# A change to a kernel

A Trainium2 kernel in raw Bass. Each change is traced through the code before it is run; then its result is given, and at the end why.

## The inputs

From the reference program:

~~~python
kernel_name = 'mk_flamingo_gated_d4_seqx_r8_8bc4fb'
~~~

The reference program's inputs, by name, type and shape:

~~~text
x: float32 [16, 128, 256]
ctx_2048: float32 [16, 128, 256]
g_xattn: float32 [4]
g_ffn: float32 [4]
L0_xattn_ssm_kernel: float32 [16, 256]
L0_xattn_D: float32 [16]
L0_ffn_router_w: float32 [64, 256]
L0_ffn_gate_up_proj: float32 [64, 128, 256]
L0_ffn_down_proj: float32 [64, 256, 64]
L0_ffn_shared_gate_w: float32 [64, 256]
L0_ffn_shared_up_w: float32 [64, 256]
L0_ffn_shared_down_w: float32 [256, 64]
L0_ffn_shared_expert_gate_w: float32 [1, 256]
L1_xattn_Wq: float32 [256, 256]
L1_xattn_Wk: float32 [256, 256]
L1_xattn_Wv: float32 [256, 256]
L1_ffn_router_w: float32 [256, 8]
L1_ffn_w1: float32 [8, 256, 1024]
L1_ffn_w2: float32 [8, 512, 256]
L1_ffn_w_gate: float32 [256, 1024]
L1_ffn_w_up: float32 [256, 1024]
L1_ffn_w_down: float32 [1024, 256]
L2_xattn_Wq: float32 [256, 256]
L2_xattn_bq: float32 [256]
L2_xattn_Wkv: float32 [256, 512]
L2_xattn_bkv: float32 [512]
L2_xattn_Wp: float32 [256, 256]
L2_xattn_bp: float32 [256]
L2_ffn_W1: float32 [1024, 256]
L2_ffn_b1: float32 [1024]
L2_ffn_W2: float32 [256, 1024]
L2_ffn_b2: float32 [256]
L2_ffn_s_act1: float32 [1]
L2_ffn_s_act2: float32 [1]
L3_ffn_w1: float32 [1024, 256]
L3_ffn_w2: float32 [256, 1024]
~~~

## The kernel

This version passes the check below. Parts that the changes do not touch are left out, as marked.

~~~python
from contextlib import ExitStack, contextmanager
import numpy as np
import concourse.bass as bass
from concourse import mybir
F32 = mybir.dt.float32
F16 = mybir.dt.float16
BF16 = mybir.dt.bfloat16
ALU = mybir.AluOpType
ACT = mybir.ActivationFunctionType
AXX = mybir.AxisListType.X
P = 128
NB = 16
D = 256
KT = D // P
T = NB * P
# ... lines 16 to 18 left out
def make_shared(nc, ctx, g_xattn, g_ffn):
    sh = Shared()
    def sb(n, shape, dt=F32):
        return ctx.enter_context(nc.sbuf_tensor(n, shape, dt))
    sh.X = sb("X", [P, NB, D])
    sh.H = sb("H", [P, NB, D])
    sh.gates = sb("gates", [P, 8])
    graw = sb("graw", [P, 8])
    sh.eps = sb("eps", [P, 1])
    sh.ident = sb("ident", [P, P])
    sh.ident16 = sb("ident16", [P, P], BF16)
    sh.identh = sb("identh", [P, P], F16)
    s_load = sh.s_load = nc.alloc_semaphore(name="setup_load")
    s_ident = nc.alloc_semaphore(name="setup_ident")
# ... lines 33 to 50 left out
    sh.graw = graw
# ... lines 52 to 56 left out
class Layernorm:
    def __init__(self, nc, ctx, sh, name):
        self.nc, self.sh = nc, sh
# ... lines 60 to 63 left out
        self.std = ctx.enter_context(nc.sbuf_tensor(name + "_std", [P, NB], F32))
        self.rstd = ctx.enter_context(nc.sbuf_tensor(name + "_rstd", [P, NB], F32))
# ... lines 66 to 94 left out
def long_convolution(nc, sh, x, ctx_flip, ctxT_flip, ssm_pad, ssm_D):
    NH, HD = 16, 8
    W = D + P
    HG = 2
    NG = NH // HG
    NP = NG // 2
    CG = 32 // HD
# ... lines 102 to 109 left out
        def sb(n, shape, dt=F32):
            return ctx.enter_context(nc.sbuf_tensor("conv_" + n, shape, dt))
# ... lines 112 to 129 left out
        rows = nc.dram_tensor("conv_rows", [4, NB, P, D], F16, kind="Internal").ap()
# ... lines 131 to 190 left out
                def queries(c):
                    act.wait_ge(s_shift, c + 1)
                    for t in range(c * Q, c * Q + Q):
                        nc.scalar.activation(sh.H[:, t, :], sh.X[:, t, :], ACT.Identity, bias=shift[:, t:t + 1],
                                             scale=rstd[:, t:t + 1]).then_inc(s_norm, 1)
                    act.wait_ge(s_norm, c * Q + Q)
                    nc.scalar.activation(parts[:, 0, quarter(c), :], sh.H[:, quarter(c), :], ACT.Copy).then_inc(s_qhi, 1)
                def values(b):
                    if b % Q == 0:
                        act.wait_ge(s_vt[b // Q], 16)
                    if b >= 2:
                        act.wait_ge(s_Y, (b - 1) * NP)
                    for mt in range(KT):
                        flat = vpad[:, b % 2, mt, :, :].rearrange("p h c -> p (h c)")
                        dst = bass.AP(flat.tensor, flat.offset, [flat.ap[0], [P + HD, NH], [1, HD]])
                        nc.scalar.activation(dst, vt[:, b, mt, :].rearrange("p (h j) -> p h j", j=HD), ACT.Copy).then_inc(s_vpad, 1)
# ... lines 207 to 311 left out
                def scores(k):
                    b, g = divmod(k, NG)
                    if g == 0:
                        pe.wait_ge(s_stack[b % 2], 192 * (b // 2 + 1))
                    if k >= NS:
                        pe.wait_ge(s_c if by_pool[k - NS] else s_Ad, counted(k - NS))
                    for first, last_column in ((0, P), (P, D)):
                        for i in range(HG):
                            at = slice(i * 32, i * 32 + R)
                            col = 0 if first == 0 else D
                            last = nc.tensor.matmul(S[:, k % NS, i, col:col + D - first], kst[at, b % 2, g % 2, g // 2, first:last_column],
                                                    qst[at, b % 2, g % 2, g // 2, first:D], start=True, stop=True, skip_group_check=True)
                    last.then_inc(s_S, 1)
                def values(q):
                    b, p = divmod(q, NP)
                    if p == 0:
                        pe.wait_ge(s_vpad, 2 * b + 2)
                        if b >= 2:
                            pe.wait_ge(s_res, b - 1)
                    for k in (2 * q, 2 * q + 1):
                        pe.wait_ge(s_Ap if by_pool[k] else s_Ad, counted(k))
                    for mt in range(KT):
                        for cg in range(4):
                            k, h = 2 * q + cg % 2, cg * CG + p
                            at = slice(cg * 32, cg * 32 + 32)
                            a = A[:, k % NA, cg // 2, :]
                            last = nc.tensor.matmul(Y[at, b % 2, mt * P:D], vpad[:, b % 2, mt, h, at], a[:, mt * D:D + mt * P],
                                                    start=mt == 0 and p == 0, stop=mt == 1 and p == NP - 1, skip_group_check=True)
                    last.then_inc(s_Y, 1)
# ... lines 341 to 351 left out
    def __init__(self, nc, ctx, sh, name, norm=None):
        self.nc, self.sh, self.norm = nc, sh, norm
# ... lines 354 to 371 left out
        nc, sh = self.nc, self.sh
# ... lines 373 to 388 left out
        nc, sh = self.nc, self.sh
# ... lines 390 to 423 left out
class NormTransposed:
# ... lines 425 to 428 left out
    def __init__(self, nc, ctx, sh, name):
        self.nc, self.sh = nc, sh
# ... lines 431 to 434 left out
        self.std, self.rstd, self.shift = (ctx.enter_context(nc.sbuf_tensor(f"{name}_{x}", [P, NB], F32)) for x in ("std", "rstd", "shift"))
# ... lines 436 to 443 left out
        nc, sh = self.nc, self.sh
# ... lines 445 to 471 left out
        nc, sh = self.nc, self.sh
# ... lines 473 to 533 left out
        self.experts, self.top, self.tiles, self.rows, self.chunk = experts, top, tiles, rows, chunk
# ... lines 535 to 537 left out
class ExpertWeights:
    FIRST = 3
    def __init__(self, nc, ctx, sh, m, w, name):
        self.nc, self.sh, self.m, self.w = nc, sh, m, w
        self.n = m.tiles // m.chunk
        self.s_load = [nc.alloc_semaphore(name=f"{name}_load{i}") for i in range(self.n)]
        self.s_hi, self.s_lo = (nc.alloc_semaphore(name=f"{name}_{x}") for x in ("hi", "lo"))
        sh.W = ctx.enter_context(nc.sbuf_tensor(name, [P, m.tiles + 2 * m.chunk, 2, TW], F16))
# ... lines 546 to 573 left out
def route(nc, sh, m, hT, load, router, weights_T, name):
    NE = m.experts
    NR = 65 if m is MOE0 else NE
    NL = NE + 8
    with ExitStack() as ctx:
        def sb(n, shape, dt=F32):
            return ctx.enter_context(nc.sbuf_tensor(f"{name}_{n}", shape, dt))
# ... lines 581 to 681 left out
def experts(nc, sh, m, load, weights_T, gate, name):
    CT = 512
# ... lines 684 to 686 left out
    with ExitStack() as ctx:
        def sb(n, shape, dt=F32):
            return ctx.enter_context(nc.sbuf_tensor(f"{name}_{n}", shape, dt))
# ... lines 690 to 697 left out
        G = ctx.enter_context(nc.psum_tensor(name + "_G", [P, 2, CT], F32))
        U = ctx.enter_context(nc.psum_tensor(name + "_U", [P, 2, CT], F32))
        O = ctx.enter_context(nc.psum_tensor(name + "_O", [P, CT // P, D], F32))
        s_wb, s_G, s_U, s_sg, s_t1, s_a, s_hi, s_lo, s_O = map(sems2, ("wb", "G", "U", "sg", "t1", "a", "hi", "lo", "O"))
        s_res = nc.alloc_semaphore(name=name + "_res")
# ... lines 703 to 721 left out
        with nc.Block() as block:
# ... lines 723 to 783 left out
            def _(pe):
# ... lines 785 to 805 left out
                def chunk(c, weights):
                    up(c, 0, 0, c * uses[0])
                    pe.wait_ge(s_res, c + 1)
                    for bank in range(2):
                        nc.tensor.matmul(O[:, 2 * bank:2 * bank + 2, :], zero[:, 0:P], zero[:, :], start=True, stop=False,
                                         skip_group_check=True)
# ... lines 812 to 828 left out
class LoadSplit:
    def __init__(self, nc, ctx, items, name):
        self.nc, self.items = nc, items
        self.s_load = [nc.alloc_semaphore(name=f"{name}_load{i}") for i in range(len(items))]
        self.s_hi = nc.alloc_semaphore(name=name + "_hi")
# ... lines 834 to 847 left out
def rms_attention(nc, sh, ctxT, weights, gate, clear):
    NH, HD = 32, 8
    SLOT = 32
    GH = P // SLOT
    NG = NH // GH
    HALF = NG // 2
    NR = 4
# ... lines 855 to 858 left out
    with ExitStack() as ctx:
        def sb(n, shape, dt=F32, where=ctx):
            return where.enter_context(nc.sbuf_tensor("rms_" + n, shape, dt))
# ... lines 862 to 867 left out
        vx = sb("vx", [P, 2, NH, SLOT])
        nothing = sb("nothing", [P, clear.shape[1]], F16)
# ... lines 870 to 884 left out
        with ExitStack() as inner:
# ... lines 886 to 928 left out
            with nc.Block() as block:
# ... lines 930 to 956 left out
                def _(act):
# ... lines 958 to 966 left out
                    for t in range(NB):
# ... lines 968 to 976 left out
                        if t % QT == 1 and t > QT:
                            c = t // QT - 1
                            act.wait_ge(s_ss, (c + 1) * QT)
                            nc.scalar.activation(root[:, c * QT:(c + 1) * QT, :], ss[:, c * QT:(c + 1) * QT, :], ACT.Sqrt, bias=eps6[:, 0:1],
                                                 scale=1.0 / HD).then_inc(s_root, 1)
                    act.wait_ge(s_ss, NB)
                    nc.scalar.activation(root[:, NB - QT:NB, :], ss[:, NB - QT:NB, :], ACT.Sqrt, bias=eps6[:, 0:1],
                                         scale=1.0 / HD).then_inc(s_root, 1)
                @block.vector
                def _(dve):
                    def queries(t):
                        dve.wait_ge(s_Q, t + 1)
                        nc.vector.tensor_copy(qkv[:, t, 0, :, :].rearrange("p h d -> p (h d)"), Qp[:, t % RING, 0:D]).then_inc(s_q, 1)
# ... lines 990 to 1014 left out
        qT = sb("qT", [P, 2, NG, P], F16)
        kT = sb("kT", [P, 2, NG, P], F16)
        E = sb("E", [P, NR, 2, HALF, P])
        oT = sb("oT", [P, 2, HALF, P])
        inv = sb("inv", [P, 2, NH // 2])
        on = sb("on", [P, 2, NH // 2, HD])
        TT = ctx.enter_context(nc.psum_tensor("rms_TT", [P, NG, P], F16))
        S = ctx.enter_context(nc.psum_tensor("rms_S", [P, 2, 2, HALF, P], F32))
        O = ctx.enter_context(nc.psum_tensor("rms_O", [P, 2, HALF, P], F32))
        B = ctx.enter_context(nc.psum_tensor("rms_B", [P, HALF, GH, SLOT], F32))
        s_TQ, s_TK, s_qT, s_kT, s_S, s_E, s_O, s_oT, s_B, s_inv, s_on, s_res = map(sem, (
            "TQ", "TK", "qT", "kT", "S", "E", "O", "oT", "B", "inv", "on", "res"))
        ROUNDS = NB * NR
        with nc.Block() as block:
# ... lines 1029 to 1036 left out
            def _(pe):
# ... lines 1038 to 1046 left out
                def keys_turned(t):
                    pe.wait_ge(s_qT, t + 1)
                    turn(t, ks, s_TK)
                def scores(n):
                    t, r = divmod(n, NR)
                    if r == 0:
                        pe.wait_ge(s_kT, t + 1)
                    if n >= 2:
                        pe.wait_ge(s_E, n - 1)
                    for i in range(HALF):
                        for jj in range(2):
                            g, j = r // 2 * HALF + i, r % 2 * 2 + jj
                            last = nc.tensor.matmul(S[:, n % 2, jj, i, :], kT[j * SLOT:(j + 1) * SLOT, t % 2, g, :],
                                                    qT[j * SLOT:(j + 1) * SLOT, t % 2, g, :], start=True, stop=True,
                                                    skip_group_check=True)
                    last.then_inc(s_S, 1)
                def values(t, half):
                    if half == 0:
                        pe.wait_ge(s_vx, t + 1)
                    pe.wait_ge(s_E, t * NR + half * 2 + 2)
                    if t:
                        pe.wait_ge(s_oT, 2 * (t - 1) + half + 1)
                    for i in range(HALF):
                        for j in range(GH):
                            at = slice(j * SLOT, (j + 1) * SLOT)
                            last = nc.tensor.matmul(O[at, half, i, :], vx[:, t % 2, (half * HALF + i) * GH + j, :], E[:, half * 2 + j // 2, j % 2, i, :],
                                                    start=True, stop=True, skip_group_check=True)
                    last.then_inc(s_O, 1)
# ... lines 1075 to 1105 left out
            def _(act):
                def queries(t):
                    act.wait_ge(s_TQ, t + 1)
                    if t >= 2:
                        act.wait_ge(s_S, (t - 1) * NR)
                    nc.scalar.activation(qT[:, t % 2, :, :], TT[:, :, :], ACT.Copy).then_inc(s_qT, 1)
                def exponentials(n):
                    t, r = divmod(n, NR)
                    act.wait_ge(s_S, n + 1)
                    if t and r % 2 == 0:
                        act.wait_ge(s_O, 2 * (t - 1) + r // 2 + 1)
                    nc.scalar.activation(E[:, r, :, :, :], S[:, n % 2, :, :, :], ACT.Exp, scale=float(HD) ** -0.5).then_inc(s_E, 1)
# ... lines 1118 to 1163 left out
def sparse_mixture(nc, sh, w, router, xs_rows, ys_rows, gate, name):
    NE, NT, NS = 8, 40, 8
    CT = 512
# ... lines 1167 to 1170 left out
    with ExitStack() as ctx:
        def sb(n, shape, dt=F32):
            return ctx.enter_context(nc.sbuf_tensor(f"{name}_{n}", shape, dt))
# ... lines 1174 to 1193 left out
        sums = sb("sums", [P, 8, NB])
        wj = sb("wj", [P, 2, NB])
        slot = sb("slot", [P, 2, NB], mybir.dt.uint32)
        per = sb("per", [P, 4, NE])
        lower = sb("lower", [P, NE, NE])
        before = sb("before", [P, NE, NE])
# ... lines 1200 to 1212 left out
        O = ctx.enter_context(nc.psum_tensor(name + "_O", [P, 4, D], F32))
# ... lines 1214 to 1240 left out
        with nc.Block() as block:
# ... lines 1242 to 1260 left out
            def _(pool):
# ... lines 1262 to 1264 left out
                nc.gpsimd.affine_select(out=tri[:, :], in_=ones[:, :], compare_op=ALU.is_gt, fill=0.0,
                                        base=0, pattern=[[1, P]], channel_multiplier=-1).then_inc(s_const, 1)
                nc.gpsimd.affine_select(out=lower[:, :, :], in_=lower[:, :, :], compare_op=ALU.is_gt, fill=0.0,
                                        base=0, pattern=[[1, NE], [-1, NE]], channel_multiplier=0).then_inc(s_const, 1)
# ... lines 1269 to 1331 left out
            def _(dve):
# ... lines 1333 to 1423 left out
                done = 0
                for i in range(UNITS):
# ... lines 1426 to 1444 left out
                    if i >= LAST + 4:
                        for k in range(done, min(done + 3, 2 * NB)):
                            combine(k)
                        done = min(done + 3, 2 * NB)
# ... lines 1449 to 1454 left out
            def _(pe):
# ... lines 1456 to 1472 left out
                def positions():
                    pe.wait_ge(s_M, 1)
                    pe.wait_ge(s_const, 3)
                    nc.tensor.matmul(CP[:, 0:NB * NE], tri[:, :], taken16[:, :, :].rearrange("p t e -> p (t e)"), start=True, stop=False,
                                     skip_group_check=True)
                    for t in range(NB):
                        n = NB - t
                        last = nc.tensor.matmul(CP[:, (t + 1) * NE:(NB + 1) * NE].rearrange("p (n e) -> p n e", e=NE), ones[:, :],
                                                taken16[:, t:t + 1, :].to_broadcast([P, n, NE]), start=False, stop=t == NB - 1,
                                                skip_group_check=True)
# ... lines 1483 to 1492 left out
                def up_slots(i, out, base, first):
                    s, pair = slots(i)
# ... lines 1495 to 1524 left out
                def down_dense(i):
# ... lines 1526 to 1530 left out
                    for sub in range(4):
                        for n, (xp, wp) in enumerate(PRODUCTS):
                            last = nc.tensor.matmul(O[:, sub, :], ap[:, i % 2, xp, sub * P:(sub + 1) * P], W[:, f, wp, 4 * P:TW],
                                                    start=f == 0 and n == 0 and sub % 2 == 0, stop=f == NS - 1 and n == 2,
                                                    skip_group_check=True)
                    return last
                def down_slots(i):
                    s, pair = slots(i)
# ... lines 1539 to 1543 left out
                    for half in range(2):
                        f = owner_of[s] + (NS + 2 * pair + half)
                        for sub in range(2):
                            lo = half * SLOT_TILE + sub * P
                            for n, (xp, wp) in enumerate(PRODUCTS):
                                last = nc.tensor.matmul(O[:, s % 2 * 2 + sub, :], ap[:, i % 2, xp, lo:lo + P], W[:, bass.ds(f, 1), wp, 4 * P:TW],
                                                        start=pair == half == sub == n == 0, stop=pair == 1 and half == 1 and n == 2,
                                                        skip_group_check=True)
# ... lines 1552 to 1571 left out
        self.nc, self.sh, self.ints, self.ready = nc, sh, ints, ready
# ... lines 1573 to 1595 left out
        def sb(n, shape, dt=F32):
            return ctx.enter_context(nc.sbuf_tensor("qf_" + n, shape, dt))
# ... lines 1598 to 1606 left out
        def sb(n, shape, dt=F32):
            return ctx.enter_context(nc.sbuf_tensor("qf_" + n, shape, dt))
# ... lines 1609 to 1661 left out
def quantised_attention(nc, sh, a, gate, next_weights, next_gate):
    NH, HD = 16, 16
    SLOT = 2 * HD
    GH = P // SLOT
    NG = NH // GH
    HALF = T // 2
    KB = HALF // P
    LN255 = float(np.log(255.0))
    with ExitStack() as ctx:
        def sb(n, shape, dt=F32, where=ctx):
            return where.enter_context(nc.sbuf_tensor("qa_" + n, shape, dt))
        def sem(n):
            return nc.alloc_semaphore(name="qa_" + n)
        qT = sb("qT", [P, NG, T], F16)
        kT = sb("kT", [P, NG, T], F16)
# ... lines 1677 to 1874 left out
        bank = lambda m: m % BANKS
# ... lines 1876 to 1887 left out
        sums = sb("sums", [P, NB * NH, QUARTERS])
# ... lines 1889 to 1892 left out
        s_qz, s_q, s_S, s_E, s_mx, s_mm2, s_nb, s_cast, s_V, s_o = map(sem, (
            "qz", "q", "S", "E", "mx", "mm2", "nb", "cast", "V", "o"))
        s_X = [sem(f"X{i}") for i in range(RING)]
        with ExitStack() as pctx:
            S = pctx.enter_context(nc.psum_tensor("qa_S", [P, BANKS, QW], F32))
            O = pctx.enter_context(nc.psum_tensor("qa_O", [P, NH * HD], F32))
            with nc.Block() as block:
                @block.sync
                def _(sp):
                    for u in range(units):
                        sp.wait_ge(s_E, exponentiated[QUARTERS * (u + 1)])
# ... lines 1904 to 1907 left out
                def _(pool):
# ... lines 1909 to 1911 left out
                    def queries(t, half, j):
                        rows = slice(j * SLOT, (j + 1) * SLOT)
                        nc.gpsimd.tensor_copy(qb[rows, half, j, :, :],
                                              qT[rows, half * 2:half * 2 + 2, t * P:(t + 1) * P]).then_inc(s_q, 1)
                        pool.wait_ge(s_q, (t * 2 + half) * GH + j + 1)
# ... lines 1917 to 1934 left out
                def _(pe):
                    def scores(m):
                        u, q = divmod(m, QUARTERS)
                        t, h = divmod(u, NH)
                        g, j = h // GH, h % GH
                        if h % 8 == 0 and q == 0:
                            pe.wait_ge(s_q, t * 2 * GH + (h // 8 + 1) * GH)
                        if m >= BANKS:
                            pe.wait_ge(s_E, exponentiated[m - BANKS + 1])
                        nc.tensor.matmul(S[:, bank(m), :], qb[:, g // 2, j, g % 2, :], kT[:, g, q * QW:(q + 1) * QW],
                                         start=True, stop=True).then_inc(s_S, 1)
                    def values(u):
                        t, h = divmod(u, NH)
                        pe.wait_ge(s_cast, u + 1)
                        if h == 0 and t >= 1:
                            pe.wait_ge(s_o, t)
                        for b in range(NB):
                            last = nc.tensor.matmul(O[:, h * HD:(h + 1) * HD], pT[:, u % RING, b, :],
                                                    V[:, b, h * HD:(h + 1) * HD], start=b == 0, stop=b == NB - 1)
                        last.then_inc(s_V, 1)
# ... lines 1955 to 1965 left out
                def _(act):
                    act.wait_ge(s_qz, 1)
                    for u in range(units):
# ... lines 1969 to 1972 left out
                        for k, (q, n) in enumerate(runs(u)):
                            b = bank(QUARTERS * u + q)
                            nc.scalar.activation(e8[:, u % RING, q * QW:(q + n) * QW], S[:, b:b + n, :].rearrange("p b c -> p (b c)"), ACT.Exp,
                                                 bias=nb[:, u % 2:u % 2 + 1], scale=sq[:, t, h:h + 1],
                                                 accum_out=sums[:, u, k:k + 1]).then_inc(s_E, 1)
                @block.vector
                def _(dve):
                    def maxima(u):
                        t, h = divmod(u, NH)
                        i, m = u % 2, QUARTERS * u
                        for q in range(QUARTERS):
                            dve.wait_ge(s_S, m + q + 1)
                            nc.vector.reduce_max(mx[:, i, q:q + 1], S[:, bank(m + q), :], axis=AXX).then_inc(s_mx, 1)
                        dve.wait_ge(s_mx, m + QUARTERS)
                        nc.vector.reduce_max(mm[:, i:i + 1], mx[:, i, :], axis=AXX).then_inc(s_mm2, 1)
                        dve.wait_ge(s_mm2, u + 1)
                        nc.vector.tensor_scalar(nb[:, i:i + 1], mm[:, i:i + 1], neg_sq[:, t, h:h + 1], LN255,
                                                ALU.mult, ALU.add).then_inc(s_nb, 1)
                    def output(t):
                        dve.wait_ge(s_V, t * NH + NH)
                        nc.vector.tensor_copy(sh.H[:, t, :], O[:, :]).then_inc(s_o, 1)
# ... lines 1994 to 1999 left out
def scaled_projection(nc, sh, sums, wp, gate, heads):
    PAIRS = NB // 2
    with ExitStack() as ctx:
        def sb(n, shape, dt=F32):
            return ctx.enter_context(nc.sbuf_tensor("qa_" + n, shape, dt))
# ... lines 2005 to 2015 left out
        with nc.Block() as block:
# ... lines 2017 to 2028 left out
            def _(dve):
# ... lines 2030 to 2036 left out
                nc.vector.reduce_sum(tot[:, :], sums[:, :, :], axis=AXX).then_inc(s_tot, 1)
# ... lines 2038 to 2073 left out
def chain_on(eng, s, start=0):
    done = [start]
    def chained(ins):
        done[0] += 1
        ins.then_inc(s, 1)
        eng.wait_ge(s, done[0])
    return chained
def quantised_ffn(nc, sh, weights):
# ... lines 2082 to 2084 left out
    CT = Q * P
    RING = 3
    w1, w2, b1, b2, c = weights.w1, weights.w2, weights.b1, weights.b2, weights.c
    with ExitStack() as ctx:
        def sb(n, shape, dt=F32):
            return ctx.enter_context(nc.sbuf_tensor("qf_" + n, shape, dt))
# ... lines 2091 to 2094 left out
        std, rstd, scale, shift = (sb(x, [P, NB]) for x in ("std", "rstd", "scale", "shift"))
# ... lines 2096 to 2103 left out
        O = ctx.enter_context(nc.psum_tensor("qf_O", [P, 2, Q, D], F32))
        (s_ones, s_stats, s_mv, s_std, s_rstd, s_scale, s_shift, s_norm, s_Z, s_ints, s_TI, s_hT, s_H, s_r, s_z, s_hq, s_D, s_O, s_res) = map(sem, (
# ... lines 2106 to 2108 left out
        with nc.Block() as block:
# ... lines 2110 to 2113 left out
            def _(pe):
# ... lines 2115 to 2136 left out
                def down(n):
                    q, f = divmod(n, NF)
                    pe.wait_ge(s_hq, n + 1)
                    for i in range(Q):
                        last = nc.tensor.matmul(O[:, q % 2, i, :], hq[:, n % 4, i * P:(i + 1) * P], w2[:, f * D:(f + 1) * D],
                                                start=False, stop=f == NF - 1, skip_group_check=True)
                    last.then_inc(s_D, 1)
                    if f == NF - 1:
                        pe.wait_ge(s_D, n + 1)
                        pe.sem_inc(s_O, 1)
# ... lines 2147 to 2151 left out
                for n in range(NQ * NF):
                    q, f = divmod(n, NF)
# ... lines 2154 to 2161 left out
            def _(act):
# ... lines 2163 to 2165 left out
                def normalise(t):
                    act.wait_ge(s_shift, t // Q + 1)
                    nc.scalar.activation(sh.H[:, t, :], sh.X[:, t, :], ACT.Identity, bias=shift[:, t:t + 1], scale=scale[:, t:t + 1]).then_inc(s_norm, 1)
# ... lines 2169 to 2172 left out
                def relu(n):
# ... lines 2174 to 2177 left out
                    nc.scalar.activation(r[:, n % RING, :], Hp[:, n % RING, :], ACT.Relu, bias=b1[:, f:f + 1], scale=c[:, 4:5]).then_inc(s_r, 1)
# ... lines 2179 to 2184 left out
                for n in range(NQ * NF):
                    q, f = divmod(n, NF)
# ... lines 2187 to 2192 left out
            def _(dve):
# ... lines 2194 to 2199 left out
                def scales(q):
# ... lines 2201 to 2203 left out
                    nc.vector.tensor_scalar(scale[:, quarter(q)], rstd[:, quarter(q)], weights.rsa[:, 0:1], None, ALU.mult).then_inc(s_scale, 1)
                    dve.wait_ge(s_scale, q + 1)
                    nc.vector.scalar_tensor_tensor(out=shift[:, quarter(q)], in0=mv[:, quarter(q), 0], scalar=-1.0, in1=scale[:, quarter(q)],
# ... lines 2207 to 2219 left out
                def output(q):
                    dve.wait_ge(s_O, q + 1)
                    for pair in range(2):
                        xs = sh.X[:, q * Q + 2 * pair:q * Q + 2 * pair + 2, :]
                        nc.vector.scalar_tensor_tensor(out=xs, in0=O[:, q % 2, 2 * pair:2 * pair + 2, :], scalar=c[:, 5:6], in1=xs, op0=ALU.mult,
# ... lines 2225 to 2234 left out
                for n in range(NQ * NF):
                    q, f = divmod(n, NF)
# ... lines 2237 to 2242 left out
class TernaryWeights:
# ... lines 2244 to 2251 left out
        def sb(n, shape, dt=F32):
            return ctx.enter_context(nc.sbuf_tensor("tf_" + n, shape, dt))
# ... lines 2254 to 2284 left out
    def first_scales(self, dve):
        nc, chained = self.nc, self.chained
        dve.wait_ge(self.s_f1, 16)
        chained(nc.vector.tensor_reduce(out=self.s1[:, :], in_=self.f1[:, :, :], axis=AXX, op=ALU.add, apply_absolute_value=True))
# ... lines 2289 to 2304 left out
    def second_scales(self, dve):
        nc, chained = self.nc, self.chained
        dve.wait_ge(self.s_f2, 16)
        chained(nc.vector.tensor_reduce(out=self.s2[:, :], in_=self.f2[:, :, :], axis=AXX, op=ALU.add, apply_absolute_value=True))
# ... lines 2309 to 2320 left out
def causal_attention(nc, sh, a, gate, next_weights):
    NH, HD = 16, 16
    SLOT = 64
    PARTS = 3 * HD
    NG = NH // 2
    HALF = NG // 2
    CW = 32
# ... lines 2328 to 2333 stand in the diff
            return ctx.enter_context(nc.sbuf_tensor("ca_" + n, shape, dt))
# ... lines 2335 to 2342 stand in the diff
        rstd = sb("rstd", [P, NB])
        shift = sb("shift", [P, NB])
        qs = sb("qs", [P, 4, NH, SLOT], F16)
        ks = sb("ks", [P, 2, NH, SLOT], F16)
        vx = sb("vx", [P, 4, NH, CW])
        qT = sb("qT", [P, 2, NG, P], F16)
# ... lines 2349 to 2360 stand in the diff
        B = ctx.enter_context(nc.psum_tensor("ca_B", [P, CG, CG, CW], F32))
        s_cx = [sem(f"cx{c}") for c in range(NB // Q)]
        (s_set, s_mask, s_mask16, s_stats, s_mv, s_std, s_rstd, s_shift, s_norm, s_qhi, s_qlo, s_khi, s_klo, s_vx, s_TQ, s_TK, s_T2, s_qT, s_kT, s_q2,
         s_S1, s_max, s_neg, s_ST, s_E, s_O, s_oT, s_B, s_inv, s_on, s_res) = map(sem, (
             "set", "mask", "mask16", "stats", "mv", "std", "rstd", "shift", "norm", "qhi", "qlo", "khi", "klo", "vx", "TQ", "TK", "T2", "qT", "kT",
             "q2", "S1", "max", "neg", "ST", "E", "O", "oT", "B", "inv", "on", "res"))
        next_weights.prepare(ctx)
        def quarter(c):
            return slice(c * Q, (c + 1) * Q)
        with nc.Block() as block:
# ... lines 2371 to 2377 left out
            def _(pool):
                nc.gpsimd.memset(maskf[:, :, :, :], 0.0).then_inc(s_set, 1)
                nc.gpsimd.memset(qs[:, :, :, :], 0.0).then_inc(s_set, 1)
                nc.gpsimd.memset(ks[:, :, :, :], 0.0).then_inc(s_set, 1)
# ... lines 2382 to 2390 stand in the diff
                    q = sh.H[:, t, :].rearrange("p (h d) -> p h d", d=HD)
                    k = cx[:, t, :].rearrange("p (h d) -> p h d", d=HD)
                    pool.wait_ge(s_norm, t + 1)
# ... lines 2394 to 2404 left out
                    for slot in (0, 2):
                        last = nc.gpsimd.tensor_copy(ks[:, t % 2, :, slot * HD:(slot + 1) * HD], k)
                    last.then_inc(s_khi, 1)
# ... lines 2408 to 2414 stand in the diff
                def deviations(c):
                    act.wait_ge(s_mv, (c + 1) * Q)
                    nc.scalar.activation(std[:, quarter(c)], mv[:, quarter(c), 1], ACT.Sqrt, bias=sh.eps[:, 0:1]).then_inc(s_std, 1)
                def normalise(t):
                    act.wait_ge(s_shift, t // Q + 1)
                    nc.scalar.activation(sh.H[:, t, :], sh.X[:, t, :], ACT.Identity, bias=shift[:, t:t + 1], scale=rstd[:, t:t + 1]).then_inc(s_norm, 1)
# ... lines 2421 to 2438 stand in the diff
                        normalise(2 * c)
                        normalise(2 * c + 1)
                act.wait_ge(s_mask, 2)
                nc.scalar.activation(mask[:, :, :, :], maskf[:, :, :, :], ACT.Copy).then_inc(s_mask16, 1)
                normalise(4)
                for t in range(AHEAD):
                    queries(t)
# ... lines 2446 to 2456 stand in the diff
            def _(dve):
                def statistics(c):
                    for t in range(c * Q, (c + 1) * Q):
# ... lines 2460 to 2463 left out
                def scales(c):
                    dve.wait_ge(s_std, c + 1)
                    nc.vector.reciprocal(rstd[:, quarter(c)], std[:, quarter(c)]).then_inc(s_rstd, 1)
# ... lines 2467 to 2486 stand in the diff
                def output(t):
                    heads = B[:, :, :, :].rearrange("p b c s -> p (b c) s")
                    dve.wait_ge(s_B, t + 1)
# ... lines 2490 to 2499 left out
                        scales(c - 1)
                scales(NB // Q - 1)
# ... lines 2502 to 2519 stand in the diff
                        next_weights.first_scales(dve)
                    if t == 2:
# ... lines 2522 to 2534 left out
            def _(pe):
                def turn(out, stack, done):
                    for g in range(NG):
                        last = nc.tensor.transpose(out[:, g, :], stack[:, 2 * g:2 * g + 2, :].rearrange("p h s -> p (h s)"), sh.identh[:, :])
                    last.then_inc(done, 1)
# ... lines 2540 to 2544 left out
                def keys_turned(t):
                    pe.wait_ge(s_klo, t + 1)
                    pe.wait_ge(s_qT, t + 1)
                    turn(TQ, ks[:, t % 2, :, :], s_TK)
                def shifted_turned(t):
                    pe.wait_ge(s_neg, t + 1)
# ... lines 2551 to 2590 stand in the diff
                    if t:
                        pe.wait_ge(s_on, t)
                    for b in range(CG):
                        last = nc.tensor.transpose(B[:, b, :, :].rearrange("p c s -> p (c s)"), oT[:, b, :], sh.ident[:, :])
                    last.then_inc(s_B, 1)
                pe.wait_ge(s_set, 6)
                pe.wait_ge(s_mask16, 1)
                queries_turned(0)
# ... lines 2599 to 2625 stand in the diff
    Q = 4
    NQ = NB // Q
    w1, w2 = weights.w1, weights.w2
    with ExitStack() as ctx:
        def sb(n, shape, dt=F32):
            return ctx.enter_context(nc.sbuf_tensor("tf_" + n, shape, dt))
# ... lines 2632 to 2645 left out
        Hp = ctx.enter_context(nc.psum_tensor("tf_H", [P, 2, F], F32))
        TP = ctx.enter_context(nc.psum_tensor("tf_TP", [P, 2, NF, P], F16))
        TI = ctx.enter_context(nc.psum_tensor("tf_TI", [P, KT, Q, P], F16))
        O = ctx.enter_context(nc.psum_tensor("tf_O", [P, 2, D], F32))
        (s_magic, s_stats, s_mv, s_std, s_rstd, s_shift, s_norm, s_am, s_inv, s_ra, s_Z, s_ints, s_TI, s_hT, s_H, s_g, s_max, s_inv2, s_ra2,
         s_z, s_gi, s_T, s_gT, s_O, s_ga, s_tmp, s_res, s_out) = map(sem, (
             "magic", "stats", "mv", "std", "rstd", "shift", "norm", "am", "inv1", "ra", "Z", "ints", "TI", "hT", "H", "g", "max", "inv2", "ra2",
             "z", "gi", "T", "gT", "O", "ga", "tmp", "res", "out"))
        def quarter(c):
            return slice(c * Q, (c + 1) * Q)
        with nc.Block() as block:
# ... lines 2657 to 2669 left out
            def _(pe):
# ... lines 2671 to 2678 left out
                def hidden(t):
# ... lines 2680 to 2682 left out
                    for half in range(2):
                        for k in range(KT):
                            for part in range(2):
                                last = nc.tensor.matmul(Hp[:, t % 2, half * 512:(half + 1) * 512], sh.hT[:, 0, k, t * P:(t + 1) * P],
                                                        w1[:, part, k, half * 512:(half + 1) * 512], start=k == 0 and part == 0,
# ... lines 2688 to 2696 left out
                def down(t):
# ... lines 2698 to 2700 left out
                    for f in range(NF):
                        last = nc.tensor.matmul(O[:, t % 2, :], gT[:, t % 2, f, :], w2[:, f, :], start=f == 0, stop=f == NF - 1,
                                                skip_group_check=True)
                    last.then_inc(s_O, 1)
# ... lines 2705 to 2716 left out
            def _(act):
# ... lines 2718 to 2720 left out
                def normalise(t):
                    act.wait_ge(s_shift, t // Q + 1)
                    nc.scalar.activation(sh.H[:, t, :], sh.X[:, t, :], ACT.Identity, bias=shift[:, t:t + 1], scale=rstd[:, t:t + 1]).then_inc(s_norm, 1)
# ... lines 2724 to 2727 left out
                def gelu(t):
# ... lines 2729 to 2731 left out
                    nc.scalar.activation(g[:, t % 2, :], Hp[:, t % 2, :], ACT.Gelu_apprx_tanh, scale=inv1[:, t:t + 1]).then_inc(s_g, 1)
# ... lines 2733 to 2737 left out
                def turned(t):
                    act.wait_ge(s_T, t + 1)
                    if t >= 2:
                        act.wait_ge(s_O, t - 1)
# ... lines 2742 to 2762 left out
            def _(dve):
# ... lines 2764 to 2775 left out
                def steps(c):
                    dve.wait_ge(s_norm, (c + 1) * Q)
                    nc.vector.tensor_reduce(out=am[:, quarter(c)], in_=sh.H[:, quarter(c), :], axis=AXX, op=ALU.max,
# ... lines 2779 to 2788 left out
                def rounded(t):
                    dve.wait_ge(s_g, t + 1)
                    nc.vector.tensor_reduce(out=am2[:, t:t + 1], in_=g[:, t % 2, :], axis=AXX, op=ALU.max, apply_absolute_value=True).then_inc(s_max, 1)
                    dve.wait_ge(s_max, t + 1)
# ... lines 2793 to 2800 left out
                def output(t):
                    dve.wait_ge(s_O, t + 1)
# ... lines 2803 to 2805 left out
                    nc.vector.scalar_tensor_tensor(out=tmp[:, t % 2, :].rearrange("q (m p) -> q m p", m=KT),
                                                   in0=O[:, t % 2, :].rearrange("q (m p) -> q m p", m=KT), scalar=ga2[:, t:t + 1],
# ... lines 2808 to 2832 left out
    before = nc.snapshot_sems()
# ... lines 2834 to 2838 left out
        sh = make_shared(nc, ctx, a["g_xattn"], a["g_ffn"])
        with own_semaphores(nc):
            long_convolution(nc, sh, a["x"], a["ctx_flip"], a["ctxT_flip"], a["ssm_pad"], a["ssm_D"])
        sh.hT = ctx.enter_context(nc.sbuf_tensor("hT", [P, 2, KT, T], F16))
# ... lines 2843 to 2874 left out
    return np.concatenate(cols, axis=2).reshape(P, F * TW)
def expert_layouts(n):
    gu = n["L0_ffn_gate_up_proj"]
    I = gu.shape[1] // 2
# ... lines 2879 to 2929 left out
~~~

## The check

Each version is built for the chip and then run in the instruction-level simulator with its race detector on. The run must end, and the outputs must be finite and agree with the reference within bounds. A version can fail by a data race, a semaphore race, a deadlock, NaN or inf, wrong values, a read of memory that it has not written, or a refusal by the build. The simulator fills memory that was never written with NaN and refuses most reads of bytes that still belong to an earlier tile.

## Change 1, to the kernel above

~~~diff
--- before.py
+++ after.py
@@ -2328,6 +2328,8 @@
     CG = P // CW
     SCALE = float(HD) ** -0.5
     AHEAD, SHIFTED = 3, 2
+    STEP = 4
+    STEPS = NH // STEP
     Q = 4
     with ExitStack() as ctx:
         def sb(n, shape, dt=F32):
@@ -2335,8 +2337,8 @@
         def sem(n):
             return nc.alloc_semaphore(name="ca_" + n)
         cx = sb("cx", [P, NB, D])
-        maskf = sb("maskf", [P, 2, HALF, P])
-        mask = sb("mask", [P, 2, HALF, P], BF16)
+        maskf = sb("maskf", [P, 2, STEP, P])
+        mask = sb("mask", [P, 2, STEP, P], BF16)
         stats = sb("stats", [P, NB, 6])
         mv = sb("mv", [P, NB, 2])
         std = sb("std", [P, NB])
@@ -2349,12 +2351,12 @@
         qT2 = sb("qT2", [P, 2, NG, P], F16)
         kT = sb("kT", [P, 4, NG, P], F16)
         m = sb("m", [P, 2, NH])
-        E = sb("E", [P, 2, 2, HALF, P])
+        E = sb("E", [P, STEPS, STEP, P])
         oT = sb("oT", [P, CG, P])
         inv = sb("inv", [P, NH])
         on = sb("on", [P, NH, HD])
-        S1 = ctx.enter_context(nc.psum_tensor("ca_S1", [P, 2, HALF, P], F32))
-        ST = ctx.enter_context(nc.psum_tensor("ca_ST", [P, 2, HALF, P], F32))
+        S1 = ctx.enter_context(nc.psum_tensor("ca_S1", [P, 2, STEP, P], F32))
+        ST = ctx.enter_context(nc.psum_tensor("ca_ST", [P, 2, STEP, P], F32))
         TQ = ctx.enter_context(nc.psum_tensor("ca_TQ", [P, NG, P], F16))
         T2 = ctx.enter_context(nc.psum_tensor("ca_T2", [P, NG, P], F16))
         O = ctx.enter_context(nc.psum_tensor("ca_O", [P, CG, P], F32))
@@ -2382,9 +2384,9 @@
                 nc.gpsimd.memset(vx[:, :, :, :], 0.0).then_inc(s_set, 1)
                 pool.wait_ge(s_set, 4)
                 nc.gpsimd.affine_select(out=maskf[:, 0, :, :], in_=maskf[:, 0, :, :], compare_op=ALU.is_ge, fill=LOW,
-                                        base=0, pattern=[[0, HALF], [-1, P]], channel_multiplier=1).then_inc(s_mask, 1)
+                                        base=0, pattern=[[0, STEP], [-1, P]], channel_multiplier=1).then_inc(s_mask, 1)
                 nc.gpsimd.affine_select(out=maskf[:, 1, :, :], in_=maskf[:, 1, :, :], compare_op=ALU.is_ge, fill=LOW,
-                                        base=0, pattern=[[0, HALF], [1, P]], channel_multiplier=-1).then_inc(s_mask, 1)
+                                        base=0, pattern=[[0, STEP], [1, P]], channel_multiplier=-1).then_inc(s_mask, 1)
                 nc.gpsimd.memset(ks[:, :, :, PARTS:PARTS + 1], 1.0).then_inc(s_set, 1)
                 nc.gpsimd.memset(vx[:, :, :, HD:HD + 1], 1.0).then_inc(s_set, 1)
                 for t in range(NB):
@@ -2408,7 +2410,7 @@
                     pool.wait_ge(s_khi, t + 1)
                     nc.gpsimd.tensor_tensor(ks[:, t % 2, :, HD:2 * HD], k, ks[:, t % 2, :, 0:HD], ALU.subtract).then_inc(s_klo, 1)
                     if t >= 4:
-                        pool.wait_ge(s_O, 2 * (t - 3))
+                        pool.wait_ge(s_O, STEPS * (t - 3))
                     nc.gpsimd.tensor_copy(vx[:, t % 4, :, 0:HD], k).then_inc(s_vx, 1)
             @block.scalar
             def _(act):
@@ -2421,18 +2423,18 @@
                 def queries(t):
                     act.wait_ge(s_TQ, t + 1)
                     if t >= 2:
-                        act.wait_ge(s_S1, 2 * (t - 1))
+                        act.wait_ge(s_S1, STEPS * (t - 1))
                     nc.scalar.activation(qT[:, t % 2, :, :], TQ[:, :, :], ACT.Copy).then_inc(s_qT, 1)
                 def shifted_queries(t):
                     act.wait_ge(s_T2, t + 1)
                     if t >= 2:
-                        act.wait_ge(s_ST, 2 * (t - 1))
+                        act.wait_ge(s_ST, STEPS * (t - 1))
                     nc.scalar.activation(qT2[:, t % 2, :, :], T2[:, :, :], ACT.Copy).then_inc(s_q2, 1)
-                def exponentials(t, r):
-                    act.wait_ge(s_ST, 2 * t + r + 1)
+                def exponentials(t, s):
+                    act.wait_ge(s_ST, STEPS * t + s + 1)
                     if t:
-                        act.wait_ge(s_O, 2 * (t - 1) + r + 1)
-                    nc.scalar.activation(E[:, r, :, :, :], ST[:, :, :, :], ACT.Exp, scale=SCALE).then_inc(s_E, 1)
+                        act.wait_ge(s_O, STEPS * (t - 1) + s + 1)
+                    nc.scalar.activation(E[:, s, :, :], ST[:, s % 2, :, :], ACT.Exp, scale=SCALE).then_inc(s_E, 1)
                 for c in range(NB // Q):
                     deviations(c)
                     if c < 2:
@@ -2446,11 +2448,13 @@
                 shifted_queries(0)
                 for t in range(NB):
                     exponentials(t, 0)
-                    if t + AHEAD < NB:
-                        queries(t + AHEAD)
                     exponentials(t, 1)
                     if t + 1 < NB:
                         shifted_queries(t + 1)
+                    exponentials(t, 2)
+                    if t + AHEAD < NB:
+                        queries(t + AHEAD)
+                    exponentials(t, 3)
                     if t + 5 < NB:
                         normalise(t + 5)
             @block.vector
@@ -2467,20 +2471,19 @@
                     dve.wait_ge(s_rstd, c + 1)
                     nc.vector.scalar_tensor_tensor(out=shift[:, quarter(c)], in0=mv[:, quarter(c), 0], scalar=-1.0, in1=rstd[:, quarter(c)],
                                                    op0=ALU.mult, op1=ALU.mult).then_inc(s_shift, 1)
-                def maxima(t, r):
-                    dve.wait_ge(s_S1, 2 * t + r + 1)
-                    out = m[:, t % 2, r * 8:(r + 1) * 8].rearrange("p (i j) -> p j i", j=2)
-                    nc.vector.reduce_max(out, S1[:, :, :, :], axis=AXX).then_inc(s_max, 1)
+                def maxima(t, s):
+                    dve.wait_ge(s_S1, STEPS * t + s + 1)
+                    nc.vector.reduce_max(m[:, t % 2, s * STEP:(s + 1) * STEP], S1[:, s % 2, :, :], axis=AXX).then_inc(s_max, 1)
                 def negated(t):
-                    dve.wait_ge(s_max, 2 * t + 2)
+                    dve.wait_ge(s_max, STEPS * (t + 1))
                     nc.vector.tensor_scalar(qs[:, t % 4, :, PARTS], m[:, t % 2, :], -1.0, None, ALU.mult).then_inc(s_neg, 1)
                 def keys(t):
                     dve.wait_ge(s_TK, t + 1)
                     if t >= 4:
-                        dve.wait_ge(s_ST, 2 * (t - 3))
+                        dve.wait_ge(s_ST, STEPS * (t - 3))
                     nc.vector.tensor_copy(kT[:, t % 4, :, :], TQ[:, :, :]).then_inc(s_kT, 1)
                 def evacuate(t):
-                    dve.wait_ge(s_O, 2 * t + 2)
+                    dve.wait_ge(s_O, STEPS * (t + 1))
                     if t:
                         dve.wait_ge(s_B, t)
                     nc.vector.tensor_copy(oT[:, :, :], O[:, :, :]).then_inc(s_oT, 1)
@@ -2502,18 +2505,22 @@
                 keys(0)
                 for t in range(SHIFTED):
                     maxima(t, 0)
+                    maxima(t, 1)
                     keys(t + 1)
-                    maxima(t, 1)
+                    maxima(t, 2)
+                    maxima(t, 3)
                     negated(t)
                 for t in range(NB):
                     if t:
                         output(t - 1)
                     if t + SHIFTED < NB:
                         maxima(t + SHIFTED, 0)
+                        maxima(t + SHIFTED, 1)
                     if t + AHEAD < NB:
                         keys(t + AHEAD)
                     if t + SHIFTED < NB:
-                        maxima(t + SHIFTED, 1)
+                        maxima(t + SHIFTED, 2)
+                        maxima(t + SHIFTED, 3)
                         negated(t + SHIFTED)
                     evacuate(t)
                     if t == 1:
@@ -2551,40 +2558,36 @@
                     if t:
                         pe.wait_ge(s_q2, t)
                     turn(T2, qs[:, t % 4, :, :], s_T2)
-                def masked(out, side, r, rows_used, left, right, done):
-                    for j in range(2):
-                        nc.tensor.matmul(out[:, j, :, :], sh.ident16[:, :], mask[:, side, :, :], start=True, stop=False, skip_group_check=True)
-                    for i in range(HALF):
-                        for j in range(2):
-                            rows = slice(j * SLOT, j * SLOT + rows_used)
-                            last = nc.tensor.matmul(out[:, j, i, :], left[rows, r * HALF + i, :], right[rows, r * HALF + i, :],
-                                                    start=False, stop=True, skip_group_check=True)
+                def masked(out, side, s, rows_used, left, right, done):
+                    nc.tensor.matmul(out[:, s % 2, :, :], sh.ident16[:, :], mask[:, side, :, :], start=True, stop=False, skip_group_check=True)
+                    for i in range(STEP):
+                        j = i % 2
+                        rows = slice(j * SLOT, j * SLOT + rows_used)
+                        last = nc.tensor.matmul(out[:, s % 2, i, :], left[rows, s * 2 + i // 2, :], right[rows, s * 2 + i // 2, :],
+                                                start=False, stop=True, skip_group_check=True)
                     last.then_inc(done, 1)
-                def scores(t, r):
-                    if r == 0:
+                def scores(t, s):
+                    if s == 0:
                         pe.wait_ge(s_qT, t + 1)
                         pe.wait_ge(s_kT, t + 1)
-                    if 2 * t + r:
-                        pe.wait_ge(s_max, 2 * t + r)
-                    masked(S1, 0, r, PARTS, qT[:, t % 2, :, :], kT[:, t % 4, :, :], s_S1)
-                def shifted_scores(t, r):
-                    if r == 0:
+                    if STEPS * t + s >= 2:
+                        pe.wait_ge(s_max, STEPS * t + s - 1)
+                    masked(S1, 0, s, PARTS, qT[:, t % 2, :, :], kT[:, t % 4, :, :], s_S1)
+                def shifted_scores(t, s):
+                    if s == 0:
                         pe.wait_ge(s_q2, t + 1)
-                    if 2 * t + r:
-                        pe.wait_ge(s_E, 2 * t + r)
-                    masked(ST, 1, r, PARTS + 1, kT[:, t % 4, :, :], qT2[:, t % 2, :, :], s_ST)
-                def values(t, r):
-                    if r == 0:
+                    if STEPS * t + s >= 2:
+                        pe.wait_ge(s_E, STEPS * t + s - 1)
+                    masked(ST, 1, s, PARTS + 1, kT[:, t % 4, :, :], qT2[:, t % 2, :, :], s_ST)
+                def values(t, s):
+                    if s == 0:
                         pe.wait_ge(s_vx, t + 1)
                         if t:
                             pe.wait_ge(s_oT, t)
-                    pe.wait_ge(s_E, 2 * t + r + 1)
-                    for pair in range(2):
-                        for c in range(CG):
-                            i, j = pair * 2 + c // 2, c % 2
-                            h = 2 * (r * HALF + i) + j
-                            last = nc.tensor.matmul(O[c * CW:(c + 1) * CW, r * 2 + pair, :], vx[:, t % 4, h, :], E[:, r, j, i, :],
-                                                    start=True, stop=True, skip_group_check=True)
+                    pe.wait_ge(s_E, STEPS * t + s + 1)
+                    for g in range(CG):
+                        last = nc.tensor.matmul(O[g * CW:(g + 1) * CW, s, :], vx[:, t % 4, s * STEP + g, :], E[:, s, g, :],
+                                                start=True, stop=True, skip_group_check=True)
                     last.then_inc(s_O, 1)
                 def turned_back(t):
                     pe.wait_ge(s_oT, t + 1)
@@ -2599,27 +2602,37 @@
                 keys_turned(0)
                 for t in range(SHIFTED):
                     scores(t, 0)
+                    scores(t, 1)
                     queries_turned(t + 1)
                     keys_turned(t + 1)
-                    scores(t, 1)
+                    scores(t, 2)
+                    scores(t, 3)
                 shifted_turned(0)
                 for t in range(NB):
                     shifted_scores(t, 0)
+                    shifted_scores(t, 1)
                     if t:
                         turned_back(t - 1)
+                    if t + 1 < NB:
+                        shifted_turned(t + 1)
                     if t + AHEAD < NB:
                         queries_turned(t + AHEAD)
                     if t + SHIFTED < NB:
                         scores(t + SHIFTED, 0)
-                    shifted_scores(t, 1)
-                    if t + AHEAD < NB:
-                        keys_turned(t + AHEAD)
+                    shifted_scores(t, 2)
                     values(t, 0)
                     if t + SHIFTED < NB:
                         scores(t + SHIFTED, 1)
-                    if t + 1 < NB:
-                        shifted_turned(t + 1)
+                    shifted_scores(t, 3)
                     values(t, 1)
+                    if t + AHEAD < NB:
+                        keys_turned(t + AHEAD)
+                    if t + SHIFTED < NB:
+                        scores(t + SHIFTED, 2)
+                    values(t, 2)
+                    if t + SHIFTED < NB:
+                        scores(t + SHIFTED, 3)
+                    values(t, 3)
                 turned_back(NB - 1)
 def ternary_ffn(nc, sh, weights, gate, out):
     F, NF = weights.F, weights.NF
~~~

### Trace

1. Hunks in order.
- Constants: `STEP = 4`, `STEPS = NH // STEP` = 4.
- `maskf`, `mask`: the HALF dim becomes STEP (HALF = NG // 2 = 4, so sizes are unchanged).
- `E`: `[P, 2, 2, HALF, P]` becomes `[P, STEPS, STEP, P]`. `S1` and `ST`: dim 1 was the row half j and is now `s % 2`.
- Pool: `affine_select` patterns renamed; the `s_O` wait becomes `STEPS * (t - 3)`.
- ACT: `s_S1`, `s_ST` and `s_O` counts become four per tile; `exponentials(t, s)` reads `ST[:, s % 2]`; loop reordered.
- DVE: `maxima(t, s)`, `negated`, `keys` and `evacuate` counts become four per tile; loop reordered.
- PE: `masked`, `scores`, `shifted_scores`, `values` are rewritten; loop reordered.

2. Sizes and banks. E per partition is 4*4*128 fp32 = 8192 bytes, as before (2*2*4*128). S1 is 2*4*128*4 bytes = two 2 KiB banks, and ST two more. TQ and T2 are 8*128*2 bytes = one bank each, O one, and B 4*4*32*4 = 2048 bytes, one. The total is eight banks. Each index `s % 2` of S1 or ST is exactly one bank.

3. Head order. `masked` uses group `s * 2 + i // 2` and half `j = i % 2`, so h = 2*(2s + i//2) + i%2 = 4s + i. `m[:, t % 2, s * STEP:(s + 1) * STEP]` takes the same heads. `values` pairs `vx[..., s * STEP + g, :]` with `E[:, s, g, :]`, writing `O[g*32.., s, :]`. The old h = 8r + 4*pair + c went to block 2r + pair; with s = 2r + pair the layout of O is the same. Closed by `s * STEP + g`.

4. Accumulation flags. The mask matmul with `start=True` covers 512 columns and all quadrants of bank `s % 2`, clearing and setting the bits there. The four products follow with `start=False` on disjoint 128-column ranges, so each adds to the mask. In `values`, every matmul starts and stops alone. Clearing bits on other columns of O loses no data, since nothing accumulates there.

5. Reuse of S1 and ST. For n = 4t + s, `scores` waits `s_max >= n - 1` from n = 2 on. n = 2 reuses bank 0 and waits for one maximum, the one that read step 0; n = 9 waits for 8, the maximum of step 7, on bank 1; n = 63 waits for 62, the maximum of step 61. ST does the same through `s_E`. A reader and the PE therefore stay in different banks.

6. Reuse of E and other rings. `exponentials(t, s)` waits `s_O >= 4(t-1)+s+1`, the values that read slot s in tile t-1. `shifted_queries(t)` waits `s_ST >= 4(t-1)`, which covers tile t-2 of `qT2`. `queries(t)` waits `s_S1 >= 4(t-1)` for `qT`. `keys(t)` waits `s_ST >= 4(t-3)`, covering tile t-4 of `kT`. `vx` waits `s_O >= 4(t-3)`, likewise tile t-4. `maxima(t+2)` overwriting `m[t%2]` follows `scores(t+2, 0)`, which follows `shifted_turned(t+1)` with its `s_neg >= t+2`. These all close.

7. Can the new PE order stall in the prologue? PE: scores(0,0), (0,1), turns of tile 1, scores(0,2) needing s_max 1. DVE: maxima(0,0), (0,1), keys(1), which needs the turn already issued. scores(1,0) needs s_max 3, and maxima(0,2) supplies it after keys(1). ACT's queries(2) needs s_S1 4, issued before turn 2. There is no cycle.

8. Loop t = 0. shifted_turned(1) needs s_neg 2 (negated(1), prologue) and s_q2 1. shifted_scores(0,2) needs s_E 1; shifted_scores(0,3) needs 2. keys_turned(3) needs s_qT 4: ACT runs exponentials 0 and 1, shifted_queries(1) (T2 turned earlier), exponential 2 (ST 3 already issued), then queries(3). scores(2,2) needs s_max 9, before keys(3) in DVE's order. scores(2,3) needs 10, also before it. values(0,3) needs s_E 4, with ST step 3 issued.

9. Loop t = 1 and the end. shifted_scores(1,0) needs s_E 3, (1,1) needs 4. turned_back(0) needs s_oT 1 from evacuate(0), after negated(2), whose inputs scores(2,3) precede it. exponentials(1,0) needs s_O 1. At t = 15 the guards remove tiles 16 to 18, leaving shifted scores, values and turned_back(14), then turned_back(15). The left-out bodies of `queries_turned` and the first pool waits cannot be inspected, but their printed partners do not move behind them. No deadlock appears.

10. Row tiles, the place where dim 1 of S1 changed meaning. Old: `out[:, j, i, :]` with `rows = slice(j * SLOT, ...)`, SLOT = 64, so rows 0–47 always wrote bank 0 and rows 64–111 always wrote bank 1. New: `out[:, s % 2, i, :]` with `j = i % 2`. For n = 0: i = 0 uses rows 0–47 into bank 0, columns 0–127; i = 1 uses rows 64–111 into bank 0, columns 128–255; i = 2 returns to rows 0–47, and i = 3 to rows 64–111. All write 128 partitions, hence all four quadrants.

11. Does something order i = 0 against i = 1? Inside the loop there is no wait; only `last.then_inc(done, 1)` follows. The Trainium skill's PSUM page says different row tiles cannot access the same bank at the same time, that software must synchronise them, and that two such writes into one bank × quadrant raise PSUM_COLLISION. Its TensorE page says matmuls in distinct row groups run concurrently, starting about 4 ns apart. In-order completion thus does not separate them, and disjoint columns do not help.

12. Is the hazard confined to the first step? `shifted_scores` uses 49 rows, 0–48 and 64–112, into one ST bank the same way, so all 64 steps of both buffers repeat it. By contrast `rms_attention` keeps `S[:, n % 2, jj, i, :]`, one bank per row tile within a round, and rounds sharing a bank are spaced by `s_E`. The convolution indexes S by its row slot i. The mask matmul, on all 128 rows, shares row groups with the products and is not such a pair.

13. Weighing. The counts, rings, layouts and order all hold. The open fault is the pair of unordered row-tile writes into one PSUM bank, met at scores(0,0) in the first tile. It is a bank conflict, present on every schedule. The remaining doubt is whether the simulator flags two TensorE writes; if it does not, the values come out right. Forecast: a PSUM bank conflict between the i = 0 and i = 1 products.

Verdict before the run: it fails with a data race (chance of passing: 36 in 100).

### Result

The version failed with a data race.

~~~text
PsumBankConflict: PSUM bank conflict (core 0): PE WRITE(ca_S1) and the earlier PE WRITE(ca_S1) both use PSUM bank 0, partitions 0-31, and nothing orders them: the earlier instruction is PE instruction #14515 and engine PE is only synchronized with PE instructions through #14513. PSUM collision: two Tensor Engine matmuls from different row tiles (stationary operands at SBUF partitions 0 and 64, tiling mode 64x128) write the same PSUM bank quadrant (partitions 0-127 and 0-127) without ordering. The PE array runs different row tiles of one tiling mode concurrently; on trn2 this is NRT error 1004 (PSUM_COLLISION) at 4 or more fp32 columns per matmul and silently wrong sums at 1-2 columns.
Prior Instruction I-34051 :  PE Matmult out=[dt.float32@ca_S1_set:[[1024, 128], [1, 128]]] in=[dt.float16@ca_kT_set:[[4096, 48], [1, 128]], dt.float16@ca_qT_set:[[2048, 48], [1, 128]]] start_tensor_calc=False stop_tensor_calc=True tile_size=(64, 128) tile_position=(0, 0) 
Current Instruction I-34052 :  PE Matmult out=[dt.float32@ca_S1_set+128:[[1024, 128], [1, 128]]] in=[dt.float16@ca_kT_set+262144:[[4096, 48], [1, 128]], dt.float16@ca_qT_set+131072:[[2048, 48], [1, 128]]] start_tensor_calc=False stop_tensor_calc=True tile_size=(64, 128) tile_position=(64, 0) 
~~~

## Trying a fix

Steps 10 and 11 found this fault: I-34051 is the `i = 0` product, tile_position (0, 0), and I-34052 the `i = 1` product, tile_position (64, 0), at `ca_S1_set+128`; both write bank 0. Step 12 adds `ST`, so a repair must give each row tile its own bank in both.

~~~diff
--- before.py
+++ after.py
@@ -2474,5 +2474,6 @@
                 def maxima(t, s):
                     dve.wait_ge(s_S1, STEPS * t + s + 1)
-                    nc.vector.reduce_max(m[:, t % 2, s * STEP:(s + 1) * STEP], S1[:, s % 2, :, :], axis=AXX).then_inc(s_max, 1)
+                    heads = m[:, t % 2, s // 2 * 8:(s // 2 + 1) * 8].rearrange("p (i j) -> p j i", j=2)
+                    nc.vector.reduce_max(heads[:, s % 2, :], S1[:, s % 2, :, :], axis=AXX).then_inc(s_max, 1)
                 def negated(t):
                     dve.wait_ge(s_max, STEPS * (t + 1))
@@ -2562,7 +2563,7 @@
                     nc.tensor.matmul(out[:, s % 2, :, :], sh.ident16[:, :], mask[:, side, :, :], start=True, stop=False, skip_group_check=True)
                     for i in range(STEP):
-                        j = i % 2
+                        j, g = s % 2, s // 2 * STEP + i
                         rows = slice(j * SLOT, j * SLOT + rows_used)
-                        last = nc.tensor.matmul(out[:, s % 2, i, :], left[rows, s * 2 + i // 2, :], right[rows, s * 2 + i // 2, :],
+                        last = nc.tensor.matmul(out[:, j, i, :], left[rows, g, :], right[rows, g, :],
                                                 start=False, stop=True, skip_group_check=True)
                     last.then_inc(done, 1)
@@ -2586,6 +2587,8 @@
                             pe.wait_ge(s_oT, t)
                     pe.wait_ge(s_E, STEPS * t + s + 1)
-                    for g in range(CG):
-                        last = nc.tensor.matmul(O[g * CW:(g + 1) * CW, s, :], vx[:, t % 4, s * STEP + g, :], E[:, s, g, :],
+                    for i in range(STEP):
+                        h = 2 * (s // 2 * STEP + i) + s % 2
+                        c = h % CG
+                        last = nc.tensor.matmul(O[c * CW:(c + 1) * CW, h // CG, :], vx[:, t % 4, h, :], E[:, s, i, :],
                                                 start=True, stop=True, skip_group_check=True)
                     last.then_inc(s_O, 1)
~~~

Even steps now use only row tile 0 in bank 0, odd steps only row tile 64 in bank 1, for `S1` and `ST` alike. Step s holds heads 8 * (s // 2) + 2 * i + s % 2; `maxima` and `values` follow that order, and `O` keeps its layout. Counts, sizes and waits stay. The risks are the indexed, strided output of `reduce_max` and a fault in the reordered loops hidden so far; both look small. Chance of passing: 86 in 100.

The patched version passed the check.

The pass confirms one row tile per bank within `S1` and `ST`, the strided `maxima` output and the reordered loops (not run on a chip). No hunk was tested alone. It cures the fault. The cause's "must" is false: waits between tiles would also serve. "only row tile 0" fits the products, not the 128-row mask matmul. Given up: contiguous heads per step, the two row tiles' overlap inside a step, and four column groups per `values` step.

## Why change 1 failed

The deciding rule is in the PSUM page of the Trainium skill: different row tiles of one tiling mode may not write one bank × quadrant unordered. Before the change, `out[:, j, i, :]` protected these lines, since the bank index was the row half itself. A chip would be harmed too: the page measured error 1004 at 4 or more fp32 columns per matmul, and these products have 128.

The trace in hindsight. Steps 10 and 11 decided it, and they hold. The recounted waits agree: `scores` at n = 9 waits for 8 and at n = 63 for 62; `shifted_scores(1, 0)` waits for 3; `scores(2, 2)` waits for 9. There are 16 × 4 = 64 steps per buffer.

Step 12's convolution comparison rests partly on the shape of that S, which is left out, and step 9 admits unseen bodies. The first result settles step 13's doubt: the simulator does flag two TensorE writes. The `ST` repeat follows from the code but is not named by the message.

The patched version keeps the change's loop order, counts and waits and passed, which agrees with steps 7 to 9: no deadlock lay behind the conflict.

To carry over. When a change re-indexes a PSUM output that row-tiled matmuls write, check that matmuls from different row tiles of one tiling mode still go to different banks, or to different quadrants of one bank, or have a wait or an explicit drain between them, since disjoint columns of one bank do not separate them.
